# A change to a kernel

A Trainium2 kernel in Tile. Each change is traced through the code before it is run; then its result is given, and at the end why.

## The inputs

From the reference program:

~~~python
kernel_name = 'mk_hybrid_d1_jaxref_r8_52f1ac'
~~~

The reference program's inputs, by name, type and shape:

~~~text
L0_attn_a_x: float32 [1, 2048, 256]
L0_attn_a_Wq: float32 [256, 256]
L0_attn_a_bq: float32 [256]
L0_attn_a_Wk: float32 [64, 256]
L0_attn_a_bk: float32 [64]
L0_attn_a_Wv: float32 [64, 256]
L0_attn_a_bv: float32 [64]
L0_attn_a_Wo: float32 [256, 256]
L0_attn_a_bo: float32 [256]
L0_attn_b_Wq: float32 [256, 256]
L0_attn_b_Wk: float32 [256, 256]
L0_attn_b_Wv: float32 [256, 256]
L0_attn_b_Wo: float32 [256, 256]
L0_ffn_gate_W_packed: int32 [2048, 128]
L0_ffn_gate_scales: float32 [2048, 8]
L0_ffn_up_W_packed: int32 [2048, 128]
L0_ffn_up_scales: float32 [2048, 8]
L0_ffn_down_W_packed: int32 [256, 1024]
L0_ffn_down_scales: float32 [256, 64]
~~~

## The kernel

This version passes the check below. Lines that stand in the diff are not repeated here, as marked.

~~~python
from contextlib import ExitStack
import concourse.bass as bass
import concourse.tile as tile
from concourse import mybir
from concourse._compat import with_exitstack
from concourse.masks import make_identity
F32 = mybir.dt.float32
U8 = mybir.dt.uint8
U32 = mybir.dt.uint32
I32 = mybir.dt.int32
FP8 = mybir.dt.float8e4
AF = mybir.ActivationFunctionType
ALU = mybir.AluOpType
AX = mybir.AxisListType
PSUM = bass.MemoryType.PSUM
P = 128
S = 2048
D = 256
NH = 16
HD = 16
NKV = 4
NG = NH // 4
MLP = 2048
NFC = MLP // P
TB = 512
NB = S // TB
NT = TB // P
EPS = 1e-5
NEG = -3.0e38
QK_SCALE = HD ** -0.5
GELU_A = 0.044715
# ... lines 32 to 48 stand in the diff
    tc: tile.TileContext,
    x: bass.AP,
    wq_a: bass.AP,
    wk_a: bass.AP,
    wv_a: bass.AP,
    wo_a: bass.AP,
    bq: bass.AP,
    bk: bass.AP,
    bv: bass.AP,
    bo: bass.AP,
    wq_b: bass.AP,
    wk_b: bass.AP,
    wv_b: bass.AP,
    wo_b: bass.AP,
    gate_p: bass.AP,
    gate_s: bass.AP,
    up_p: bass.AP,
    up_s: bass.AP,
    down_p: bass.AP,
    down_s: bass.AP,
    rope_cos: bass.AP,
    rope_sin: bass.AP,
    out: bass.AP,
# ... lines 72 to 80 stand in the diff
        return psum.tile([P, 512], F32, tag="m", name="ps_m")
    xt = []
    for b in range(NB):
        xb = const.tile([P, NT, D], F32, tag=f"x{b}", name=f"x{b}")
        nc.sync.dma_start(
# ... lines 86 to 103 stand in the diff
        nc.scalar.dma_start(out=bqkv[:, at : at + n], in_=src.broadcast_to([P, n]))
    cos_t = const.tile([P, S // P, HD], F32, tag="cos", name="cos_t")
# ... lines 106 to 128 stand in the diff
    nc.gpsimd.memset(neg_half, -0.5)
# ... lines 130 to 150 stand in the diff
        return xn
    def dequant_steps(pool):
        def unpack(src, scale, lo, hi):
            q = pool.tile([P, TB], I32, tag="dq_q", name="dq_q")
            nc.sync.dma_start(out=q, in_=src) if len(src.shape) == 2 else nc.sync.dma_start(
                out=q.rearrange("p (c h) -> p c h", h=D), in_=src
            )
            s = pool.tile([P, TB], F32, tag="dq_s", name="dq_s")
            for r in range(8):
                rows = s[16 * r : 16 * (r + 1), :]
                row = scale(r)
                if len(row.shape) == 3:
                    rows = rows.rearrange("p (c h) -> p c h", h=D)
                nc.gpsimd.dma_start(out=rows, in_=row.broadcast_to(list(rows.shape)))
            b8 = pool.tile([P, TB], U8, tag="dq_b", name="dq_b")
            nc.gpsimd.tensor_copy(b8, q.bitcast(U8).rearrange("p (n k) -> p n k", k=4)[:, :, 0])
            w = b8.bitcast(U32)
            n = TB // 4
            mag, sgn = 0x1C1C1C1C, 0x80808080
            t = pool.tile([P, n], U32, tag="dq_t", name="dq_t")
            v = pool.tile([P, n], U32, tag="dq_v", name="dq_v")
            nc.vector.tensor_scalar(t, w, 2, mag, ALU.logical_shift_left, ALU.bitwise_and)
            nc.vector.tensor_scalar(v, w, 4, sgn, ALU.logical_shift_left, ALU.bitwise_and)
            el = pool.tile([P, n], U32, tag="dq_l", name="dq_l")
            nc.vector.tensor_tensor(el, t, v, ALU.bitwise_or)
            t2 = pool.tile([P, n], U32, tag="dq_t2", name="dq_t2")
            v2 = pool.tile([P, n], U32, tag="dq_v2", name="dq_v2")
            nc.vector.tensor_scalar(t2, w, 2, mag, ALU.logical_shift_right, ALU.bitwise_and)
            nc.vector.tensor_scalar(v2, w, sgn, None, ALU.bitwise_and)
            eh = pool.tile([P, n], U32, tag="dq_h", name="dq_h")
            nc.vector.tensor_tensor(eh, t2, v2, ALU.bitwise_or)
            for bits, to in ((el, lo), (eh, hi)):
                code, sc = bits.bitcast(FP8), s
                if len(to.shape) == 3:
                    code = code.rearrange("p (c h) -> p c h", h=D)
                    sc = sc.rearrange("p (c h) -> p c h", h=D)
                nc.vector.scalar_tensor_tensor(to, code, 64.0, sc, ALU.mult, ALU.mult)
        steps = []
        for k in range(MLP // TB):
            cols = slice(k * TB, (k + 1) * TB)
            for src, sc, w in ((gate_p, gate_s, wg), (up_p, up_s, wu)):
                steps.append(
                    lambda src=src, sc=sc, w=w, cols=cols: unpack(
                        src[:, cols], lambda r: sc[r : r + 1, cols], w[:, 0, cols], w[:, 1, cols]
                    )
                )
        d_p = down_p.rearrange("(c p) h -> p c h", p=P)
        d_s = down_s.rearrange("(c r) h -> r c h", r=8)
        for k in range(4):
            cc = slice(2 * k, 2 * k + 2)
            w = wd[:, 4 * k : 4 * k + 4, :].rearrange("p (c b) h -> p b c h", b=2)
            steps.append(
                lambda cc=cc, w=w: unpack(
                    d_p[:, cc, :], lambda r: d_s[r : r + 1, cc, :], w[:, 0], w[:, 1]
# ... lines 205 to 523 stand in the diff
    from concourse.bass_utils import run_bass_kernel_spmd
    def weight(name):
        return np.ascontiguousarray(np.asarray(inputs[name]).T)
    def row(name):
        return np.ascontiguousarray(inputs[name]).reshape(1, -1)
    def features(name):
        a = np.asarray(inputs[name]).T
        a = a.reshape(a.shape[0], MLP // 256, P, 2).transpose(0, 1, 3, 2)
        return np.ascontiguousarray(a).reshape(-1, MLP)
    inv_freq = np.float32(1.0) / np.float32(10000.0) ** (
        np.arange(0, HD, 2, dtype=np.float32) / np.float32(HD)
    )
    freqs = np.arange(S, dtype=np.float32)[:, None] * inv_freq[None, :]
    cos = np.repeat(np.cos(freqs), 2, axis=1)
    sin = np.stack((-np.sin(freqs), np.sin(freqs)), axis=-1).reshape(S, HD)
    a, b, f = "L0_attn_a_", "L0_attn_b_", "L0_ffn_"
    arrays = {
        "x": np.ascontiguousarray(inputs[a + "x"]).reshape(S, D),
        "wq_a": weight(a + "Wq"), "wk_a": weight(a + "Wk"), "wv_a": weight(a + "Wv"),
        "wo_a": weight(a + "Wo"),
        "bq": row(a + "bq"), "bk": row(a + "bk"), "bv": row(a + "bv"), "bo": row(a + "bo"),
        "wq_b": weight(b + "Wq"), "wk_b": weight(b + "Wk"), "wv_b": weight(b + "Wv"),
        "wo_b": weight(b + "Wo"),
        "gate_p": features(f + "gate_W_packed"), "gate_s": features(f + "gate_scales"),
        "up_p": features(f + "up_W_packed"), "up_s": features(f + "up_scales"),
        "down_p": weight(f + "down_W_packed"), "down_s": weight(f + "down_scales"),
        "rope_cos": np.ascontiguousarray(cos, dtype=np.float32),
        "rope_sin": np.ascontiguousarray(sin, dtype=np.float32),
    }
    nc = bacc.Bacc("TRN2", target_bir_lowering=False, num_devices=1)
    args = [
        nc.dram_tensor(name, v.shape, mybir.dt.from_np(v.dtype), kind="ExternalInput").ap()
        for name, v in arrays.items()
    ]
    args.append(nc.dram_tensor("out", (S, D), F32, kind="ExternalOutput").ap())
    with tile.TileContext(nc) as tc:
        tile_hybrid_layers(tc, *args)
    r = run_bass_kernel_spmd(nc, [arrays], core_ids=[0])
    return r.results[0]["out"].reshape(1, S, D)
~~~

## The check

Each version is built for the chip and then run in the instruction-level simulator with its race detector on. The run must end, and the outputs must be finite and agree with the reference within bounds. A version can fail by a data race, a semaphore race, a deadlock, NaN or inf, wrong values, a read of memory that it has not written, or a refusal by the build. The simulator fills memory that was never written with NaN and refuses most reads of bytes that still belong to an earlier tile. Tile gives a tile its slot at its first write; tiles of one tag take their slots in the order in which the code first writes them, while other ready work may be reordered; a deadlock over slots is found when the kernel is built. The race detector takes semaphore waits and drains, with what follows from them, as order. Queue order serves between TensorE's matmuls and transposes, except in the row-tile case below; on another engine it does not order a compute instruction's write after an earlier compute instruction's read, whatever the distance. It also counts as data races, when nothing orders them, two engines on one PSUM bank and 32-partition quadrant, reads included; two matmuls from different row tiles of one tiling mode into one bank and quadrant; and two Pool instructions in which different Q7 cores both read or both write the same 16 partitions, the cores being counted from each operand's start partition. A wait on an engine's compute instruction covers its earlier compute instructions. Most reads of SBUF or PSUM bytes last written under another tensor's name are refused, padding included.

## Change 1, to the kernel above

~~~diff
--- before.py
+++ after.py
@@ -32,17 +32,33 @@
 GELU_C = 0.7978845608028654
 VW = HD + 1
 V_PAD = 32 - VW
-def weave(main, side):
-    done = 0
-    for n, step in enumerate(main):
-        step()
-        want = (n + 1) * len(side) // len(main)
-        while done < want:
-            side[done]()
-            done += 1
-    while done < len(side):
-        side[done]()
-        done += 1
+def staged(stages, n):
+    return [
+        lambda f=f, i=at - k: f(i)
+        for at in range(n + len(stages) - 1)
+        for k, f in reversed(list(enumerate(stages)))
+        if 0 <= at - k < n
+    ]
+class Fill:
+    def __init__(self):
+        self.queue = []
+        self.ahead = 0.0
+    def add(self, pieces):
+        self.queue += pieces
+    def spend(self, cost):
+        self.ahead += cost
+        while self.queue and self.ahead >= self.queue[0][0]:
+            piece = self.queue.pop(0)
+            self.ahead -= piece[0]
+            piece[1]()
+        if not self.queue:
+            self.ahead = 0.0
+    def flush(self, upto=None):
+        while self.queue and (upto is None or any(p[2] == upto for p in self.queue)):
+            self.queue.pop(0)[1]()
+        self.ahead = 0.0
+    def left(self):
+        return sum(p[0] for p in self.queue)
 @with_exitstack
 def tile_hybrid_layers(
     ctx: ExitStack,
@@ -72,9 +88,12 @@
 ):
     nc = tc.nc
     const = ctx.enter_context(tc.tile_pool(name="const", bufs=1))
+    wts = ctx.enter_context(tc.tile_pool(name="wts", bufs=1))
     psum = ctx.enter_context(tc.tile_pool(name="psum", bufs=1, space=PSUM))
     def ps_s():
-        return psum.tile([P, 2, 512], F32, tag="s", name="ps_s", bufs=3)
+        return psum.tile([P, 2, 512], F32, tag="s", name="ps_s", bufs=2)
+    def ps_g():
+        return psum.tile([P, 512], F32, tag="g", name="ps_g", bufs=2)
     def ps_av():
         return psum.tile([P, 512], F32, tag="av", name="ps_av")
     def ps_m():
@@ -86,18 +105,18 @@
             out=xb, in_=x[b * TB : (b + 1) * TB, :].rearrange("(t p) d -> p t d", p=P)
         )
         xt.append(xb)
-    def load_w(parts, tag):
+    def load_w(parts, tag, queue):
         width = sum(w.shape[1] for w in parts)
-        t = const.tile([P, 2, width], F32, tag=tag, name=tag)
+        t = wts.tile([P, 2, width], F32, tag=tag, name=tag)
         at = 0
         for w in parts:
             n = w.shape[1]
-            nc.scalar.dma_start(
+            queue.dma_start(
                 out=t[:, :, at : at + n], in_=w.rearrange("(c p) n -> p c n", p=P)
             )
             at += n
         return t
-    wqkv_a = load_w([wq_a, wk_a, wv_a], "wqkv_a")
+    wqkv_a = load_w([wq_a, wk_a, wv_a], "wqkv", nc.scalar)
     bqkv = const.tile([P, D + 2 * 64], F32, tag="bqkv", name="bqkv")
     for src, at in ((bq, 0), (bk, D), (bv, D + 64)):
         n = src.shape[1]
@@ -106,23 +125,24 @@
     sin_t = const.tile([P, S // P, HD], F32, tag="sin", name="sin_t")
     nc.scalar.dma_start(out=cos_t, in_=rope_cos.rearrange("(t p) d -> p t d", p=P))
     nc.scalar.dma_start(out=sin_t, in_=rope_sin.rearrange("(t p) d -> p t d", p=P))
-    wo_a_t = load_w([wo_a], "wo_a")
+    wo_a_t = load_w([wo_a], "wo", nc.scalar)
     bo_t = const.tile([P, D], F32, tag="bo", name="bo_t")
     nc.scalar.dma_start(out=bo_t, in_=bo.broadcast_to([P, D]))
-    wqkv_b = load_w([wq_b, wk_b, wv_b], "wqkv_b")
-    wo_b_t = load_w([wo_b], "wo_b")
+    wqkv_t, wo_ts = {0: wqkv_a}, {0: wo_a_t}
+    def load_second():
+        wqkv_t[1] = load_w([wq_b, wk_b, wv_b], "wqkv", nc.sync)
     ident = const.tile([P, P], F32, tag="ident", name="ident")
     make_identity(nc, ident)
-    mask = const.tile([P, TB], F32, tag="mask", name="mask")
+    mask = const.tile([P, 1, P], F32, tag="mask", name="mask")
     nc.gpsimd.memset(mask, 0.0)
     nc.gpsimd.affine_select(
-        out=mask[:, TB - P :], in_=mask[:, TB - P :], pattern=[[-1, P]],
+        out=mask, in_=mask, pattern=[[0, 1], [-1, P]],
         compare_op=ALU.is_ge, fill=NEG, base=0, channel_multiplier=1,
     )
-    mask_k = const.tile([P, 2, P], F32, tag="mask_k", name="mask_k")
+    mask_k = const.tile([P, 1, P], F32, tag="mask_k", name="mask_k")
     nc.gpsimd.memset(mask_k, 0.0)
     nc.gpsimd.affine_select(
-        out=mask_k, in_=mask_k, pattern=[[0, 2], [1, P]],
+        out=mask_k, in_=mask_k, pattern=[[0, 1], [1, P]],
         compare_op=ALU.is_ge, fill=NEG, base=0, channel_multiplier=-1,
     )
     neg_half = const.tile([P, NT], F32, tag="neg_half", name="neg_half")
@@ -130,21 +150,38 @@
     wg = const.tile([P, 2, MLP], F32, tag="wg", name="wg")
     wu = const.tile([P, 2, MLP], F32, tag="wu", name="wu")
     wd = const.tile([P, NFC, D], F32, tag="wd", name="wd")
+    q_pad = const.tile([P, NT, NG, 4, 32], F32, tag="q_pad", name="q_pad")
+    nc.gpsimd.memset(q_pad, 0.0)
+    k_pads = []
+    for n in range(2):
+        k_pad = const.tile([P, NG, 4, 32], F32, tag=f"k_pad{n}", name=f"k_pad{n}")
+        nc.gpsimd.memset(k_pad, 0.0)
+        nc.gpsimd.memset(k_pad[:, :, :, HD : HD + 1], 1.0)
+        k_pads.append(k_pad)
+    vv = []
+    for b in range(NB):
+        v_b = const.tile([P, NT, NH * VW + V_PAD], F32, tag=f"v{b}", name=f"v{b}")
+        nc.gpsimd.memset(v_b, 0.0)
+        ones = v_b[:, :, : NH * VW].rearrange("p t (h c) -> p t h c", c=VW)
+        nc.gpsimd.memset(ones[:, :, :, HD : HD + 1], 1.0)
+        vv.append(v_b)
     small = ctx.enter_context(tc.tile_pool(name="small", bufs=2))
-    def layernorm_stats(xb):
-        stats = small.tile([P, NT, 6], F32, tag="stats", name="stats")
-        mv = small.tile([P, NT, 2], F32, tag="mv", name="mv")
-        for i in range(NT):
+    wk = ctx.enter_context(tc.tile_pool(name="wk", bufs=2))
+    def layernorm_stats(xb, tiles, tag):
+        stats = small.tile([P, NT, 6], F32, tag="stats" + tag, name="stats")
+        mv = small.tile([P, NT, 2], F32, tag="mv" + tag, name="mv")
+        for i in tiles:
             nc.vector.bn_stats(stats[:, i, :], xb[:, i, :])
             nc.vector.bn_aggr(mv[:, i, :], stats[:, i, :])
-        ve = small.tile([P, NT], F32, tag="ve", name="ve")
-        nc.vector.tensor_scalar(ve, mv[:, :, 1], EPS, None, ALU.add)
-        rstd = small.tile([P, NT], F32, tag="rstd", name="rstd")
-        nc.gpsimd.tensor_tensor(rstd, ve, neg_half, ALU.pow)
+        own = slice(tiles[0], tiles[-1] + 1)
+        ve = small.tile([P, NT], F32, tag="ve" + tag, name="ve")
+        nc.vector.tensor_scalar(ve[:, own], mv[:, own, 1], EPS, None, ALU.add)
+        rstd = small.tile([P, NT], F32, tag="rstd" + tag, name="rstd")
+        nc.gpsimd.tensor_tensor(rstd[:, own], ve[:, own], neg_half[:, own], ALU.pow)
         return mv, rstd
-    def normed(xb, i, stats):
+    def normed(xb, i, stats, tag):
         mv, rstd = stats
-        xn = small.tile([P, D], F32, tag="xn", name="xn", bufs=3)
+        xn = small.tile([P, D], F32, tag="xn" + tag, name="xn", bufs=1)
         nc.vector.tensor_scalar(
             xn, xb[:, i, :], mv[:, i, 0:1], rstd[:, i : i + 1], ALU.subtract, ALU.mult
         )
@@ -205,319 +242,362 @@
                 )
             )
         return steps
-    def attention(first, wqkv, wo_t, extra_steps):
-        kvh = NKV if first else NH
-        vw = kvh * VW + V_PAD
-        with ExitStack() as es:
-            kv = es.enter_context(tc.tile_pool(name="kv", bufs=1))
-            wk = es.enter_context(tc.tile_pool(name="wk", bufs=2))
-            extra = extra_steps(wk) if extra_steps else []
-            q_pad = kv.tile([P, NT, NG, 4, 32], F32, tag="q_pad", name="q_pad")
-            nc.gpsimd.memset(q_pad, 0.0)
-            k_pads = []
-            for n in range(2):
-                k_pad = kv.tile([P, NG, 4, 32], F32, tag=f"k_pad{n}", name=f"k_pad{n}")
-                nc.gpsimd.memset(k_pad, 0.0)
-                nc.gpsimd.memset(k_pad[:, :, :, HD : HD + 1], 1.0)
-                k_pads.append(k_pad)
-            kT, vv = [], []
-            for b in range(NB):
-                kT.append(kv.tile([P, NG, TB], F32, tag=f"kT{b}", name=f"kT{b}"))
-                v_b = kv.tile([P, NT, vw], F32, tag=f"v{b}", name=f"v{b}")
-                nc.gpsimd.memset(v_b, 0.0)
-                ones = v_b[:, :, : kvh * VW].rearrange("p t (h c) -> p t h c", c=VW)
-                nc.gpsimd.memset(ones[:, :, :, HD : HD + 1], 1.0)
-                vv.append(v_b)
-            q1T = {}
-            q2T = {}
-            att = {}
-            def prep_steps(b):
-                xb = xt[b]
-                held = {}
-                def begin():
-                    held["stats"] = layernorm_stats(xb)
-                    q1T[b] = wk.tile([P, NG, TB], F32, tag="q1T", name="q1T", bufs=1)
-                def project(i):
-                    xn = normed(xb, i, held["stats"])
-                    if first:
-                        nc.gpsimd.tensor_tensor(xb[:, i, :], xb[:, i, :], bo_t, ALU.add)
-                    pt = ps_m()
-                    for c in range(2):
-                        nc.tensor.transpose(
-                            pt[:, c * P : (c + 1) * P], xn[:, c * P : (c + 1) * P], ident
-                        )
-                    xnT = wk.tile([P, 2, P], F32, tag="xnT", name="xnT")
-                    nc.scalar.copy(xnT, pt[:, : 2 * P].rearrange("p (c t) -> p c t", c=2))
-                    width = wqkv.shape[2]
-                    k_pad = k_pads[i % 2]
-                    v_to = vv[b][:, i, : kvh * VW].rearrange("p (h c) -> p h c", c=VW)[:, :, :HD]
-                    q_to = q_pad[:, i].rearrange("p g j c -> p (g j) c")[:, :, :HD]
-                    if first:
-                        pq = ps_s()[:, 0, :]
-                        for c in range(2):
-                            nc.tensor.matmul(
-                                pq[:, :width], lhsT=xnT[:, c, :], rhs=wqkv[:, c, :],
-                                start=(c == 0), stop=(c == 1),
-                            )
-                        qkv = wk.tile([P, width], F32, tag="qkv", name="qkv")
-                        nc.vector.tensor_tensor(qkv, pq[:, :width], bqkv, ALU.add)
-                        nqk = NH + NKV
-                        qk = qkv[:, : nqk * HD].rearrange("p (h d) -> p h d", d=HD)
-                        t = b * NT + i
-                        cos_b = cos_t[:, t : t + 1, :].broadcast_to([P, nqk, HD])
-                        m1 = wk.tile([P, nqk, HD], F32, tag="m1", name="m1")
-                        nc.gpsimd.tensor_tensor(m1, qk, cos_b, ALU.mult)
-                        m2 = wk.tile([P, nqk, HD], F32, tag="m2", name="m2")
-                        pair = qk.rearrange("p h (f two) -> p h f two", two=2)
-                        m2p = m2.rearrange("p h (f two) -> p h f two", two=2)
-                        sin_p = sin_t[:, t : t + 1, :].rearrange("p h (f two) -> p h f two", two=2)
-                        for to, of in ((0, 1), (1, 0)):
-                            nc.gpsimd.tensor_tensor(
-                                m2p[:, :, :, to], pair[:, :, :, of],
-                                sin_p[:, :, :, to].broadcast_to([P, nqk, HD // 2]), ALU.mult,
-                            )
-                        nc.vector.tensor_tensor(q_to, m1[:, :NH, :], m2[:, :NH, :], ALU.add)
-                        k1, k2 = (
-                            m[:, NH:, :].unsqueeze(2).broadcast_to([P, NKV, 4, HD]) for m in (m1, m2)
-                        )
-                        nc.vector.tensor_tensor(k_pad[:, :, :, :HD], k1, k2, ALU.add)
-                        nc.scalar.copy(
-                            v_to, qkv[:, nqk * HD :].rearrange("p (h d) -> p h d", d=HD)
-                        )
-                    else:
-                        pt = ps_s()
-                        pq, pv = pt[:, 0, :], pt[:, 1, :]
-                        for c in range(2):
-                            nc.tensor.matmul(
-                                pq, lhsT=xnT[:, c, :], rhs=wqkv[:, c, : 2 * D],
-                                start=(c == 0), stop=(c == 1),
-                            )
-                        for c in range(2):
-                            nc.tensor.matmul(
-                                pv[:, :D], lhsT=xnT[:, c, :], rhs=wqkv[:, c, 2 * D :],
-                                start=(c == 0), stop=(c == 1),
-                            )
-                        heads = pq.rearrange("p (h d) -> p h d", d=HD)
-                        nc.vector.tensor_copy(q_to, heads[:, :NH, :])
-                        nc.scalar.copy(
-                            k_pad.rearrange("p g j c -> p (g j) c")[:, :, :HD], heads[:, NH:, :]
-                        )
-                        nc.scalar.copy(v_to, pv[:, :D].rearrange("p (h d) -> p h d", d=HD))
-                def turn(i):
-                    toks = slice(i * P, (i + 1) * P)
-                    for of, to, pt in (
-                        (k_pads[i % 2], kT[b], ps_m()), (q_pad[:, i], q1T[b], ps_s()[:, 0, :])
-                    ):
-                        for g in range(NG):
-                            nc.tensor.transpose(
-                                pt[:, g * P : (g + 1) * P],
-                                of[:, g].rearrange("p j c -> p (j c)"), ident,
-                            )
-                        nc.scalar.copy(to[:, :, toks], pt.rearrange("p (g t) -> p g t", g=NG))
-                steps = [begin]
-                for i in range(NT):
-                    steps += [lambda i=i: project(i), lambda i=i: turn(i)]
-                return steps
-            def max_steps(b, g):
-                held = {}
-                def begin():
-                    held["mx"] = wk.tile([P, NT, 4, NB], F32, tag="mx", name="mx")
-                def scores(i, c):
-                    w = TB if c < b else (i + 1) * P
-                    pts = [ps_s(), ps_s()]
-                    for j in range(4):
-                        rows = slice(32 * j, 32 * j + HD)
-                        nc.tensor.matmul(
-                            pts[j // 2][:, j % 2, :w],
-                            lhsT=q1T[b][rows, g, i * P : (i + 1) * P],
-                            rhs=kT[c][rows, g, :w], start=True, stop=True,
-                        )
-                    to = held["mx"][:, i, :, c]
-                    if c < b:
-                        for pr in range(2):
-                            nc.vector.tensor_reduce(
-                                to[:, 2 * pr : 2 * pr + 2], pts[pr], AX.X, ALU.max
-                            )
-                    else:
-                        for j in range(4):
-                            junk = wk.tile([P, TB], F32, tag="junk", name="junk", bufs=1)
-                            nc.vector.tensor_tensor_reduce(
-                                out=junk[:, :w], in0=pts[j // 2][:, j % 2, :w],
-                                in1=mask[:, TB - w :], scale=1.0, scalar=NEG,
-                                op0=ALU.add, op1=ALU.max, accum_out=to[:, j : j + 1],
-                            )
-                def end():
-                    nc.vector.tensor_reduce(
-                        q_pad[:, :, g, :, HD], held["mx"][:, :, :, : b + 1], AX.X, ALU.max,
-                        negate=True,
-                    )
-                    pt = ps_m()
-                    for i in range(NT):
-                        nc.tensor.transpose(
-                            pt[:, i * P : (i + 1) * P],
-                            q_pad[:, i, g].rearrange("p j c -> p (j c)"), ident,
-                        )
-                    q2T[b, g] = wk.tile([P, TB], F32, tag="q2T", name="q2T")
-                    nc.scalar.copy(q2T[b, g], pt)
-                return (
-                    [begin]
-                    + [lambda i=i, c=c: scores(i, c) for i in range(NT) for c in range(b + 1)]
-                    + [end]
-                )
-            def value_steps(b, g):
-                nk = NT * (b + 1)
-                held = {"pending": None}
-                def begin():
-                    held["av"] = ps_av()
-                def values():
-                    kt, q0, es_ = held["pending"]
-                    for j in range(4):
-                        h = g if first else 4 * g + j
-                        nc.tensor.matmul(
-                            held["av"][32 * j : 32 * j + 32, q0:],
-                            lhsT=vv[kt // NT][:, kt % NT, h * VW : h * VW + 32],
-                            rhs=es_[j // 2][:, j % 2, q0:],
-                            start=(kt == 0), stop=(kt == nk - 1),
-                        )
-                def key_tile(kt):
-                    q0 = max(0, kt - NT * b) * P
-                    es_ = []
-                    pts = [ps_s(), ps_s()]
-                    for j in range(4):
-                        rows = slice(32 * j, 32 * j + HD + 1)
-                        nc.tensor.matmul(
-                            pts[j // 2][:, j % 2, q0:],
-                            lhsT=kT[kt // NT][rows, g, (kt % NT) * P : (kt % NT + 1) * P],
-                            rhs=q2T[b, g][rows, q0:], start=True, stop=True,
-                        )
-                    for pt in pts:
-                        if kt >= NT * b:
-                            nc.vector.tensor_tensor(
-                                pt[:, :, q0 : q0 + P], pt[:, :, q0 : q0 + P], mask_k, ALU.add
-                            )
-                        e = wk.tile([P, 2, TB], F32, tag="e", name="e", bufs=4)
-                        nc.scalar.activation(e[:, :, q0:], pt[:, :, q0:], AF.Exp, scale=QK_SCALE)
-                        es_.append(e)
-                    if held["pending"] is not None:
-                        values()
-                    held["pending"] = (kt, q0, es_)
-                def end():
-                    values()
-                    o = wk.tile([P, TB], F32, tag="o", name="o")
-                    nc.scalar.copy(o, held["av"])
-                    pt = ps_m()
-                    for i in range(NT):
-                        nc.tensor.transpose(
-                            pt[:, i * P : (i + 1) * P], o[:, i * P : (i + 1) * P], ident
-                        )
-                    heads = pt.rearrange("p (t j c) -> p t j c", t=NT, c=32)
-                    rec = wk.tile([P, NT, 4], F32, tag="rec", name="rec")
-                    nc.vector.reciprocal(rec, heads[:, :, :, HD])
-                    if g == 0:
-                        att[b] = wk.tile([P, NT, NG, 4, HD], F32, tag="att", name="att", bufs=1)
+    kT, q1T, q2T, att = {}, {}, {}, {}
+    def qkv_steps(layer, b):
+        first = layer == 0
+        wqkv = wqkv_t[layer]
+        kvh = NH if layer else NKV
+        xb = xt[b]
+        held = {}
+        def begin():
+            held["stats"] = layernorm_stats(xb, range(NT), "a")
+            nc.gpsimd.memset(q_pad[:, :, :, :, HD : HD + 1], 0.0)
+            q1T[layer, b] = wk.tile([P, NG, TB], F32, tag="q1T", name="q1T", bufs=1)
+            kT[layer, b] = wk.tile([P, NG, TB], F32, tag="kT", name="kT", bufs=4)
+        def norm(i):
+            held["xn", i] = normed(xb, i, held["stats"], "a")
+            if first:
+                nc.gpsimd.tensor_tensor(xb[:, i, :], xb[:, i, :], bo_t, ALU.add)
+        def turn_x(i):
+            xn = held["xn", i]
+            pt = ps_m()
+            for c in range(2):
+                nc.tensor.transpose(pt[:, c * P : (c + 1) * P], xn[:, c * P : (c + 1) * P], ident)
+            xnT = wk.tile([P, 2, P], F32, tag="xnT", name="xnT", bufs=1)
+            nc.scalar.copy(xnT, pt[:, : 2 * P].rearrange("p (c t) -> p c t", c=2))
+            held["xnT", i] = xnT
+        def project(i):
+            xnT = held["xnT", i]
+            width = wqkv.shape[2]
+            k_pad = k_pads[i % 2]
+            v_to = vv[b][:, i, : kvh * VW].rearrange("p (h c) -> p h c", c=VW)[:, :, :HD]
+            q_to = q_pad[:, i].rearrange("p g j c -> p (g j) c")[:, :, :HD]
+            if first:
+                pq = ps_s()[:, 0, :]
+                for c in range(2):
+                    nc.tensor.matmul(
+                        pq[:, :width], lhsT=xnT[:, c, :], rhs=wqkv[:, c, :],
+                        start=(c == 0), stop=(c == 1),
+                    )
+                qkv = wk.tile([P, width], F32, tag="qkv", name="qkv", bufs=1)
+                nc.vector.tensor_tensor(qkv, pq[:, :width], bqkv, ALU.add)
+                nqk = NH + NKV
+                qk = qkv[:, : nqk * HD].rearrange("p (h d) -> p h d", d=HD)
+                t = b * NT + i
+                cos_b = cos_t[:, t : t + 1, :].broadcast_to([P, nqk, HD])
+                m1 = wk.tile([P, nqk, HD], F32, tag="m1", name="m1", bufs=1)
+                nc.gpsimd.tensor_tensor(m1, qk, cos_b, ALU.mult)
+                m2 = wk.tile([P, nqk, HD], F32, tag="m2", name="m2", bufs=1)
+                pair = qk.rearrange("p h (f two) -> p h f two", two=2)
+                m2p = m2.rearrange("p h (f two) -> p h f two", two=2)
+                sin_p = sin_t[:, t : t + 1, :].rearrange("p h (f two) -> p h f two", two=2)
+                for to, of in ((0, 1), (1, 0)):
+                    nc.gpsimd.tensor_tensor(
+                        m2p[:, :, :, to], pair[:, :, :, of],
+                        sin_p[:, :, :, to].broadcast_to([P, nqk, HD // 2]), ALU.mult,
+                    )
+                held["m", i] = m1, m2
+                nc.scalar.copy(v_to, qkv[:, nqk * HD :].rearrange("p (h d) -> p h d", d=HD))
+            else:
+                pt = ps_s()
+                pq, pv = pt[:, 0, :], pt[:, 1, :]
+                for c in range(2):
+                    nc.tensor.matmul(
+                        pq, lhsT=xnT[:, c, :], rhs=wqkv[:, c, : 2 * D],
+                        start=(c == 0), stop=(c == 1),
+                    )
+                for c in range(2):
+                    nc.tensor.matmul(
+                        pv[:, :D], lhsT=xnT[:, c, :], rhs=wqkv[:, c, 2 * D :],
+                        start=(c == 0), stop=(c == 1),
+                    )
+                heads = pq.rearrange("p (h d) -> p h d", d=HD)
+                nc.vector.tensor_copy(q_to, heads[:, :NH, :])
+                nc.scalar.copy(
+                    k_pad.rearrange("p g j c -> p (g j) c")[:, :, :HD], heads[:, NH:, :]
+                )
+                nc.scalar.copy(v_to, pv[:, :D].rearrange("p (h d) -> p h d", d=HD))
+        def rotate(i):
+            if first:
+                m1, m2 = held["m", i]
+                q_to = q_pad[:, i].rearrange("p g j c -> p (g j) c")[:, :, :HD]
+                nc.vector.tensor_tensor(q_to, m1[:, :NH, :], m2[:, :NH, :], ALU.add)
+                k1, k2 = (m[:, NH:, :].unsqueeze(2).broadcast_to([P, NKV, 4, HD]) for m in (m1, m2))
+                nc.vector.tensor_tensor(k_pads[i % 2][:, :, :, :HD], k1, k2, ALU.add)
+        def turn(of, to, pt, i):
+            toks = slice(i * P, (i + 1) * P)
+            for g in range(NG):
+                nc.tensor.transpose(
+                    pt[:, g * P : (g + 1) * P], of[:, g].rearrange("p j c -> p (j c)"), ident
+                )
+            nc.scalar.copy(to[:, :, toks], pt.rearrange("p (g t) -> p g t", g=NG))
+        def turn_k(i):
+            turn(k_pads[i % 2], kT[layer, b], ps_m(), i)
+        def turn_q(i):
+            turn(q_pad[:, i], q1T[layer, b], ps_s()[:, 0, :], i)
+        return [begin] + staged([norm, turn_x, project, rotate, turn_k, turn_q], NT)
+    def max_steps(layer, b, g):
+        held = {}
+        def begin():
+            held["mx"] = wk.tile([P, NT, 4, NB], F32, tag="mx", name="mx")
+        def scores(i, c):
+            w = TB if c < b else (i + 1) * P
+            pts = [ps_s(), ps_s()]
+            for j in range(4):
+                rows = slice(32 * j, 32 * j + 32)
+                nc.tensor.matmul(
+                    pts[j // 2][:, j % 2, :w],
+                    lhsT=q1T[layer, b][rows, g, i * P : (i + 1) * P],
+                    rhs=kT[layer, c][rows, g, :w], start=True, stop=True,
+                )
+            to = held["mx"][:, i, :, c]
+            for pr, pt in enumerate(pts):
+                if c == b:
                     nc.vector.tensor_tensor(
-                        att[b][:, :, g], heads[:, :, :, :HD],
-                        rec.unsqueeze(3).broadcast_to([P, NT, 4, HD]), ALU.mult,
-                    )
-                return [begin] + [lambda kt=kt: key_tile(kt) for kt in range(nk)] + [end]
-            def out_steps(b):
-                def project(i):
-                    flat = att[b][:, i].rearrange("p g j c -> p (g j c)")
-                    pt = ps_m()
-                    for c in range(2):
-                        nc.tensor.transpose(
-                            pt[:, c * P : (c + 1) * P], flat[:, c * P : (c + 1) * P], ident
-                        )
-                    aT = wk.tile([P, 2, P], F32, tag="aT", name="aT")
-                    nc.scalar.copy(aT, pt[:, : 2 * P].rearrange("p (c t) -> p c t", c=2))
-                    po = ps_s()[:, 0, :]
-                    for c in range(2):
-                        nc.tensor.matmul(
-                            po[:, :D], lhsT=aT[:, c, :], rhs=wo_t[:, c, :],
-                            start=(c == 0), stop=(c == 1),
-                        )
-                    nc.vector.tensor_tensor(xt[b][:, i, :], po[:, :D], xt[b][:, i, :], ALU.add)
-                return [lambda i=i: project(i) for i in range(NT)]
-            units = [(b, g) for b in range(NB) for g in range(NG)]
-            for step in prep_steps(0) + max_steps(0, 0):
-                step()
-            per_unit = -(-len(extra) // (len(units) // 2))
-            for n, (b, g) in enumerate(units):
-                side = []
-                if g == 0 and b > 0:
-                    side += out_steps(b - 1)
-                side += extra[n * per_unit : (n + 1) * per_unit]
-                if n + 1 < len(units):
-                    nb, ng = units[n + 1]
-                    if nb > b:
-                        side += prep_steps(nb)
-                    side += max_steps(nb, ng)
-                weave(value_steps(b, g), side)
-            for step in out_steps(NB - 1):
-                step()
-    def mlp(last):
-        with tc.tile_pool(name="ff", bufs=2) as ff:
-            xnT = {}
-            def prep_steps(b):
-                held = {}
-                def begin():
-                    held["stats"] = layernorm_stats(xt[b])
-                    xnT[b] = ff.tile([P, 2, TB], F32, tag="xnT", name="xnT")
-                def turn(i):
-                    xn = normed(xt[b], i, held["stats"]).rearrange("p (f two) -> p two f", two=2)
-                    pt = ps_m()
-                    for c in range(2):
-                        nc.tensor.transpose(pt[:, c * P : (c + 1) * P], xn[:, c, :], ident)
-                    nc.scalar.copy(
-                        xnT[b][:, :, i * P : (i + 1) * P],
-                        pt[:, : 2 * P].rearrange("p (c t) -> p c t", c=2),
-                    )
-                return [begin] + [lambda i=i: turn(i) for i in range(NT)]
-            for step in prep_steps(0):
-                step()
-            for b in range(NB):
-                inter = ff.tile([P, NFC, TB], F32, tag="inter", name="inter")
-                def features(fc, b=b, inter=inter):
-                    pt = ps_s()
-                    for k, w in ((0, wg), (1, wu)):
-                        for c in range(2):
-                            nc.tensor.matmul(
-                                pt[:, k, :], lhsT=w[:, c, fc * P : (fc + 1) * P],
-                                rhs=xnT[b][:, c, :], start=(c == 0), stop=(c == 1),
-                            )
-                    gate, up = pt[:, 0, :], pt[:, 1, :]
-                    sq = ff.tile([P, TB], F32, tag="sq", name="sq")
-                    nc.scalar.activation(sq, gate, AF.Square)
-                    po = ff.tile([P, TB], F32, tag="po", name="po")
-                    nc.gpsimd.tensor_scalar(po, sq, GELU_A, 1.0, ALU.mult, ALU.add)
-                    u = ff.tile([P, TB], F32, tag="u", name="u")
-                    nc.vector.tensor_tensor(u, gate, po, ALU.mult)
-                    th = ff.tile([P, TB], F32, tag="th", name="th")
-                    nc.scalar.activation(th, u, AF.Tanh, scale=GELU_C)
-                    a = ff.tile([P, TB], F32, tag="a", name="a")
-                    nc.vector.scalar_tensor_tensor(a, th, 1.0, gate, ALU.add, ALU.mult)
-                    nc.vector.scalar_tensor_tensor(
-                        inter[:, fc, :], a, 0.5, up, ALU.mult, ALU.mult
-                    )
-                weave(
-                    [lambda fc=fc: features(fc) for fc in range(NFC)],
-                    prep_steps(b + 1) if b + 1 < NB else [],
-                )
-                for i in range(NT):
-                    po = ps_m() if i % 2 else ps_av()
-                    for fc in range(NFC):
-                        nc.tensor.matmul(
-                            po[:, :D], lhsT=inter[:, fc, i * P : (i + 1) * P], rhs=wd[:, fc, :],
-                            start=(fc == 0), stop=(fc == NFC - 1),
-                        )
-                    nc.vector.tensor_tensor(xt[b][:, i, :], po[:, :D], xt[b][:, i, :], ALU.add)
-                    if last:
-                        r = (b * NT + i) * P
-                        nc.sync.dma_start(out=out[r : r + P, :], in_=xt[b][:, i, :])
-    attention(True, wqkv_a, wo_a_t, dequant_steps)
-    mlp(False)
-    attention(False, wqkv_b, wo_b_t, None)
-    mlp(True)
+                        pt[:, :, w - P : w], pt[:, :, w - P : w],
+                        mask.broadcast_to([P, 2, P]), ALU.add,
+                    )
+                nc.vector.tensor_reduce(
+                    to[:, 2 * pr : 2 * pr + 2], pt[:, :, :w], AX.X, ALU.max
+                )
+        def gather():
+            nc.vector.tensor_reduce(
+                q_pad[:, :, g, :, HD], held["mx"][:, :, :, : b + 1], AX.X, ALU.max, negate=True
+            )
+        def turn():
+            pt = ps_m()
+            for i in range(NT):
+                nc.tensor.transpose(
+                    pt[:, i * P : (i + 1) * P], q_pad[:, i, g].rearrange("p j c -> p (j c)"), ident
+                )
+            q2T[layer, b, g] = wk.tile([P, TB], F32, tag="q2T", name="q2T")
+            nc.scalar.copy(q2T[layer, b, g], pt)
+        return (
+            [begin]
+            + [lambda i=i, c=c: scores(i, c) for i in range(NT) for c in range(b + 1)]
+            + [gather]
+        ), turn
+    def value_steps(layer, b, g):
+        nk = NT * (b + 1)
+        held = {"pending": None}
+        def values():
+            kt, q0, es_ = held["pending"]
+            if kt == 0:
+                held["av"] = ps_av()
+            for j in range(4):
+                h = 4 * g + j if layer else g
+                nc.tensor.matmul(
+                    held["av"][32 * j : 32 * j + 32, q0:],
+                    lhsT=vv[kt // NT][:, kt % NT, h * VW : h * VW + 32],
+                    rhs=es_[j // 2][:, j % 2, q0:],
+                    start=(kt == 0), stop=(kt == nk - 1),
+                )
+        def key_tile(kt):
+            q0 = max(0, kt - NT * b) * P
+            es_ = []
+            pts = [ps_s(), ps_s()]
+            for j in range(4):
+                rows = slice(32 * j, 32 * j + 32)
+                nc.tensor.matmul(
+                    pts[j // 2][:, j % 2, q0:],
+                    lhsT=kT[layer, kt // NT][rows, g, (kt % NT) * P : (kt % NT + 1) * P],
+                    rhs=q2T[layer, b, g][rows, q0:], start=True, stop=True,
+                )
+            for pt in pts:
+                if kt >= NT * b:
+                    nc.vector.tensor_tensor(
+                        pt[:, :, q0 : q0 + P], pt[:, :, q0 : q0 + P],
+                        mask_k.broadcast_to([P, 2, P]), ALU.add,
+                    )
+                e = wk.tile([P, 2, TB], F32, tag="e", name="e", bufs=4)
+                nc.scalar.activation(e[:, :, q0:], pt[:, :, q0:], AF.Exp, scale=QK_SCALE)
+                es_.append(e)
+            if held["pending"] is not None:
+                values()
+            held["pending"] = (kt, q0, es_)
+        def end():
+            values()
+            o = wk.tile([P, TB], F32, tag="o", name="o", bufs=1)
+            nc.scalar.copy(o, held["av"])
+            held["o"] = o
+        def divide():
+            o = held["o"]
+            pt = ps_m()
+            for i in range(NT):
+                nc.tensor.transpose(pt[:, i * P : (i + 1) * P], o[:, i * P : (i + 1) * P], ident)
+            heads = pt.rearrange("p (t j c) -> p t j c", t=NT, c=32)
+            rec = wk.tile([P, NT, 4], F32, tag="rec", name="rec")
+            nc.vector.reciprocal(rec, heads[:, :, :, HD])
+            if g == 0:
+                att[layer, b] = wk.tile([P, NT, NG, 4, HD], F32, tag="att", name="att", bufs=1)
+            nc.vector.tensor_tensor(
+                att[layer, b][:, :, g], heads[:, :, :, :HD],
+                rec.unsqueeze(3).broadcast_to([P, NT, 4, HD]), ALU.mult,
+            )
+        costs = [(TB - max(0, kt - NT * b) * P) / TB for kt in range(nk)]
+        return [lambda kt=kt: key_tile(kt) for kt in range(nk)], costs, end, divide
+    def out_steps(layer, b):
+        held = {}
+        if layer not in wo_ts:
+            wo_ts[layer] = load_w([wo_b], "wo", nc.sync)
+        wo_t = wo_ts[layer]
+        def turn(i):
+            flat = att[layer, b][:, i].rearrange("p g j c -> p (g j c)")
+            pt = ps_m()
+            for c in range(2):
+                nc.tensor.transpose(pt[:, c * P : (c + 1) * P], flat[:, c * P : (c + 1) * P], ident)
+            aT = wk.tile([P, 2, P], F32, tag="aT", name="aT", bufs=1)
+            nc.scalar.copy(aT, pt[:, : 2 * P].rearrange("p (c t) -> p c t", c=2))
+            held[i] = aT
+        def project(i):
+            po = ps_s()[:, 0, :]
+            for c in range(2):
+                nc.tensor.matmul(
+                    po[:, :D], lhsT=held[i][:, c, :], rhs=wo_t[:, c, :],
+                    start=(c == 0), stop=(c == 1),
+                )
+            nc.vector.tensor_tensor(xt[b][:, i, :], po[:, :D], xt[b][:, i, :], ALU.add)
+        return staged([turn, project], NT)
+    def mlp_pieces(layer, b, half):
+        tiles = range(half * (NT // 2), (half + 1) * (NT // 2))
+        n = TB // 2
+        held = {}
+        def begin():
+            held["stats"] = layernorm_stats(xt[b], tiles, "f")
+            held["xnT"] = wk.tile([P, 2, n], F32, tag="ff_x", name="ff_x", bufs=1)
+            held["inter"] = wk.tile([P, NFC, n], F32, tag="inter", name="inter", bufs=1)
+        def norm(i):
+            held["xn", i] = normed(xt[b], tiles[i], held["stats"], "f")
+        def turn(i):
+            xn = held["xn", i].rearrange("p (f two) -> p two f", two=2)
+            pt = ps_m()
+            for c in range(2):
+                nc.tensor.transpose(pt[:, c * P : (c + 1) * P], xn[:, c, :], ident)
+            nc.scalar.copy(
+                held["xnT"][:, :, i * P : (i + 1) * P],
+                pt[:, : 2 * P].rearrange("p (c t) -> p c t", c=2),
+            )
+        def product(w, f2):
+            pt = ps_g()
+            for k in range(2):
+                fc = 2 * f2 + k
+                for c in range(2):
+                    nc.tensor.matmul(
+                        pt[:, k * n : (k + 1) * n], lhsT=w[:, c, fc * P : (fc + 1) * P],
+                        rhs=held["xnT"][:, c, :], start=(c == 0), stop=(c == 1),
+                    )
+            return pt
+        def inter(f2):
+            return held["inter"][:, 2 * f2 : 2 * f2 + 2, :].rearrange("p k t -> p (k t)")
+        def gate(f2):
+            pt = product(wg, f2)
+            gs = wk.tile([P, TB], F32, tag="gs", name="gs")
+            nc.scalar.copy(gs, pt)
+            cube = wk.tile([P, TB], F32, tag="cube", name="cube", bufs=1)
+            nc.gpsimd.tensor_tensor(cube, gs, gs, ALU.mult)
+            nc.gpsimd.tensor_scalar(cube, cube, GELU_A, 1.0, ALU.mult, ALU.add)
+            held["gate", f2] = gs, cube
+        def up(f2):
+            pt = product(wu, f2)
+            gs, cube = held["gate", f2]
+            nc.vector.scalar_tensor_tensor(inter(f2), gs, 0.5, pt, ALU.mult, ALU.mult)
+            nc.vector.tensor_tensor(gs, cube, gs, ALU.mult)
+            nc.scalar.activation(gs, gs, AF.Tanh, scale=GELU_C)
+        def join(f2):
+            nc.vector.scalar_tensor_tensor(
+                inter(f2), held["gate", f2][0], 1.0, inter(f2), ALU.add, ALU.mult
+            )
+        def down(i, part):
+            if part == 0:
+                held["po"] = ps_g()
+            po, t = held["po"], tiles[i]
+            for fc in range(4 * part, 4 * part + 4):
+                nc.tensor.matmul(
+                    po[:, :D], lhsT=held["inter"][:, fc, i * P : (i + 1) * P], rhs=wd[:, fc, :],
+                    start=(fc == 0), stop=(fc == NFC - 1),
+                )
+            if part == 3:
+                nc.vector.tensor_tensor(xt[b][:, t, :], po[:, :D], xt[b][:, t, :], ALU.add)
+                if layer == 1:
+                    r = (b * NT + t) * P
+                    nc.sync.dma_start(out=out[r : r + P, :], in_=xt[b][:, t, :])
+        pieces = [(0.1, begin)]
+        pieces += [(0.15, f) for f in staged([norm, turn], NT // 2)]
+        steps = staged([gate, up, join], NFC // 2)
+        pieces += [(3.6 * (NFC // 2) / len(steps), f) for f in steps]
+        for i in range(NT // 2):
+            for part in range(4):
+                pieces.append((1.8, lambda i=i, part=part: down(i, part)))
+        return [(c, f, (layer, b)) for c, f in pieces]
+    class Slices:
+        def __init__(self):
+            self.all = wk.tile([P, NFC * TB // 2], F32, tag="inter", name="dq", bufs=1)
+            self.at, self.known = 0, {}
+        def tile(self, shape, dtype, tag, name):
+            words = shape[1] * mybir.dt.size(dtype) // 4
+            places = self.known.setdefault(tag, [])
+            if len(places) < 2:
+                places.append(self.at)
+                self.at += words
+                at = places[-1]
+            else:
+                at = places[0]
+                places.reverse()
+            part = self.all[:, at : at + words]
+            return part if dtype == F32 else part.bitcast(dtype)
+    units = [(l, b, g) for l in range(2) for b in range(NB) for g in range(NG)]
+    extra = dequant_steps(Slices())
+    per_unit = -(-len(extra) // NG)
+    fill = Fill()
+    to_come = sum(p[0] for p in mlp_pieces(0, 0, 0)) * 2 * (2 * NB - 1)
+    steps_to_come = sum(sum(value_steps(*u)[1]) for u in units[NG:])
+    steps, turn = max_steps(*units[0])
+    for step in qkv_steps(0, 0) + steps + [turn]:
+        step()
+    late = []
+    for n, (l, b, g) in enumerate(units):
+        side, late = late, []
+        if g == 0 and n > 0:
+            pl, pb, _ = units[n - 1]
+            side += out_steps(pl, pb)
+            side.append(
+                lambda pl=pl, pb=pb: fill.add(mlp_pieces(pl, pb, 0) + mlp_pieces(pl, pb, 1))
+            )
+        side += extra[n * per_unit : (n + 1) * per_unit]
+        turn = None
+        if n + 1 < len(units):
+            nl, nb, ng = units[n + 1]
+            if (nl, nb) != (l, b):
+                if nl == 1:
+                    side.append(lambda nb=nb: fill.flush(upto=(0, nb)))
+                side += qkv_steps(nl, nb)
+                if (nl, nb) == (0, NB - 1):
+                    side.append(load_second)
+            steps, turn = max_steps(nl, nb, ng)
+            side += steps
+        tiles, costs, end, divide = value_steps(l, b, g)
+        done = 0
+        for k, tile_step in enumerate(tiles):
+            tile_step()
+            want = min(len(side), -(-(k + 1) * len(side) // max(1, len(tiles) - 1)))
+            while done < want:
+                side[done]()
+                done += 1
+            if n >= NG:
+                before = fill.left()
+                fill.spend(to_come / steps_to_come * costs[k])
+                to_come -= before - fill.left()
+                steps_to_come = max(1.0, steps_to_come - costs[k])
+        if turn:
+            turn()
+        end()
+        late = [divide]
+    for step in late + out_steps(1, NB - 1):
+        step()
+    fill.flush()
+    for half in range(2):
+        for piece in mlp_pieces(1, NB - 1, half):
+            piece[1]()
 def kernel(**inputs):
     import numpy as np
     import concourse.bacc as bacc
~~~

### Trace

1. The diff, in order.
- `weave` gives way to `staged` (skewed emission) and `Fill` (a cost-driven queue).
- New pool `wts`. PSUM tag `s` drops from 3 to 2 bufs, and tag `g` is added with 2.
- `load_w` takes a queue. Tags `wqkv` and `wo` are shared by both layers, with bufs=1.
- `mask` and `mask_k` become [P,1,P]. `q_pad`, `k_pads` and `vv` move to `const`, at full width for both layers.
- Layernorm takes tile ranges and tags; `xn` goes to one buffer.
- Attention and MLP are flattened over 32 units. `kT` has bufs=4, scores use 32 rows, and the MLP runs in half blocks.
- `Slices` carves the dequant scratch out of tag `inter`.

2. PSUM: `s` is 2 × 2 banks, `g` is 2, `av` 1 and `m` 1, which makes 8 × 2 KiB. The Trainium skill's PSUM page gives 8 banks, so this fits exactly.

3. SBUF, bytes per partition, padded to 32.
- const: x 16384, bqkv 1536, cos and sin 2048, bo 1024, ident and two masks 1536, neg_half 32, wg/wu/wd 49152, q_pad 8192, k_pads 4096, v 4×4608=18432. Sum 102432.
- wts: 6144+2048=8192.
- small: stats 384, mv, ve and rstd 384, two xn 2048. Sum 2816.
- wk: xnT 1024, qkv 1536, m1 and m2 2560, q1T 8192, kT 32768, mx 512, q2T 4096, e 16384, o 2048, rec 128, att 4096, aT 1024, ff_x 2048, inter 16384, gs 4096, cube 2048. Sum 98944.
- Total 212384. The Trainium skill's SBUF page gives about 208 KiB usable, or 212992. It fits with a few hundred bytes left, which is thin.

4. `Slices`: does the carving overrun 4096 words? dq_q and dq_s take 512 words each, dq_b takes 512·1/4=128, and six U32 tiles take 128 each: 1920, doubled 3840. The third call on a tag returns `places[0]` and reverses, so the fourth returns the other. Twelve extra steps at `per_unit` 3 are all emitted in units 0 to 3. Spending starts at `if n >= NG`, and the first mlp pieces are added in unit 4. The tile under `inter` is thus finished with before `up(0)` first writes the next one.

5. Do all side steps run? For nk=4, `want` reaches len(side) at k=2; for nk=16, at k=14. All are emitted inside their unit.

6. One-buffer tags under `staged`. For qkv the order is norm0; turn_x0, norm1; project0, turn_x1, norm2; rotate0, project1, turn_x2, norm3; turn_k0, rotate1, project2, turn_x3. Every rewrite of `xn`, `xnT`, `m1` or `m2` follows its last reader in code order. `k_pads[0]` is rewritten by project2 (layer 1) after turn_k0, and by rotate2 (layer 0) later still. aT alternates turn and project. gs has two buffers, and gate2 comes after join0; cube is rewritten by gate1 after up0. No slot waits on a reader written later.

7. Can the fifth `kT` deadlock? `kT[1,0]` takes the slot of `kT[0,0]` at turn_k0, in unit 15 = (0,3,3). The side there has 1+1+25+6=33 steps and turn_k0 is index 13. `want` is ceil((k+1)·33/15), which reaches 14 at k=5. `kT[0,0]` is read by key tiles 0 to 3 only, all emitted by then, and the layer 0 maxima are done. It closes.

8. In the same unit, layer 1's `project(0)` overwrites `vv[0][:, 0]`. It is index 6, emitted after key_tile(2), while `values` for kt=0 was emitted in key_tile(1). project1 is index 10, after key_tile(4); the read of row 1 was in key_tile(2). Later rows lag further. The old values are read first in code order, so Tile's tracking protects them.

9. Shared weights: `load_second` follows `qkv_steps(0,3)` in unit 11, and `wqkv_t[1]` is looked up first at unit 15. `wo_b` is loaded when `out_steps(1,0)` is built at n=20, after `out_steps(0,3)` was emitted in unit 16. Both slots hand over cleanly.

10. Scores now contract over 32 rows: could row 16 spoil the maxima? `begin` memsets q_pad column HD to 0 before the turn into q1T, and `gather` rewrites it only after all turn_q steps of that block. k column 16 is 1, so the product is zero. Rows 17 to 31 are zero from the const memsets. For value scores, row 16 gives −max·1. The last block's `turn` over q_pad for (b,3) ran at the end of unit (b,2), before the memset. The values hold.

11. The mask: p − col ≥ 0 keeps 0, so keys after the query get NEG on columns w−P to w. The in-place add has one PSUM input and one SBUF input, which VectorE allows; the reduction over `[:, :, :w]` reads only written columns.

12. PSUM conflicts: j=0..3 go to four separate banks, one row tile each, and reuse waits on the slot's readers. `values` writes four quadrants of `av`, each opened by its own start at kt=0. In `product`, the k=1 start clears bits of the whole bank, as the Trainium skill's PSUM page says, but the k=0 group is already complete and its data stays. `down` holds one `g` tile across four parts, and no other `g` request falls between them in the FIFO queue.

13. Layer 0 value width: head 3 reads columns 51 to 82, of which 68 upward are memset zeros. These reach only output rows beyond HD, which are discarded and finite.

14. MLP arithmetic: inter = 0.5·g·up, gs = tanh(c·g(1+a·g²)), join gives (gs+1)·inter. That is the former product. Feature index 2·f2+k matches the flattened columns. mv, ve and rstd are read only within `own`.

15. Residual order: `fill.flush(upto=(0, nb))` precedes `qkv_steps(1, nb)`; mlp pieces enter only after that block's out steps; the last block's halves follow `fill.flush()`. `divide` heads the next unit's side, before out_steps and before the next `end` rewrites `o`. All output rows are stored.

16. Calls such as `mask.broadcast_to` and `mybir.dt.size` rest on the builder; nothing printed speaks against them. The riskiest access is the reuse of `kT` and `vv` across layers in unit 15, closed by `want`, which emits the rewrites after the old readers. The thin SBUF margin remains the main doubt. The forecast is a pass.

Verdict before the run: it passes the check (chance of passing: 76 in 100).

### Result

The version passed the check. It also gave the right result on a Trainium2 chip.

## Why change 1 passed

A near version produced NaN or inf:

~~~text
NonfiniteError: dt.float32@ps_s_328_set:[[1024, 128], [1, 1024]]_acted has 3 nonfinite elements, 0.002288818359375%
~~~

From that version to this one:

~~~diff
--- before.py
+++ after.py
@@ -140,4 +140,10 @@
         compare_op=ALU.is_ge, fill=NEG, base=0, channel_multiplier=1,
     )
+    mask_k = const.tile([P, 1, P], F32, tag="mask_k", name="mask_k")
+    nc.gpsimd.memset(mask_k, 0.0)
+    nc.gpsimd.affine_select(
+        out=mask_k, in_=mask_k, pattern=[[0, 1], [1, P]],
+        compare_op=ALU.is_ge, fill=NEG, base=0, channel_multiplier=-1,
+    )
     neg_half = const.tile([P, NT], F32, tag="neg_half", name="neg_half")
     nc.gpsimd.memset(neg_half, -0.5)
@@ -399,12 +405,11 @@
                 )
             for pt in pts:
+                if kt >= NT * b:
+                    nc.vector.tensor_tensor(
+                        pt[:, :, q0 : q0 + P], pt[:, :, q0 : q0 + P],
+                        mask_k.broadcast_to([P, 2, P]), ALU.add,
+                    )
                 e = wk.tile([P, 2, TB], F32, tag="e", name="e", bufs=4)
                 nc.scalar.activation(e[:, :, q0:], pt[:, :, q0:], AF.Exp, scale=QK_SCALE)
-                if kt >= NT * b:
-                    nc.gpsimd.affine_select(
-                        out=e[:, :, q0 : q0 + P], in_=e[:, :, q0 : q0 + P],
-                        pattern=[[0, 2], [1, P]], compare_op=ALU.is_ge, fill=0.0, base=0,
-                        channel_multiplier=-1,
-                    )
                 es_.append(e)
             if held["pending"] is not None:
~~~

The easiest place to break is the order of mask and exponential on the diagonal key tiles. The subtracted maximum in `q_pad[:, :, g, :, HD]` comes from masked scores, so it bounds only keys that a query may see. A later key's score can exceed it without limit.

In `key_tile`, `mask_k.broadcast_to([P, 2, P])` is added before `AF.Exp`. It pushes those scores to about -3.0e38, and the exponential gives 0.

The near version exponentiated first and zeroed `e` afterwards with `affine_select`. Its message names the `acted` result from a `ps_s` tile as nonfinite: 3 of 128 × 1024 elements, which is 0.0022888%. Width 1024 means `q0` is 0; a diagonal tile there is `kt == NT * b`. With `QK_SCALE` 0.25, a masked score about 355 above the maximum overflows fp32. The message gives no positions, but before the activation the two versions differ only by `mask_k`, which is zero except on masked keys, and this version passes; so those 3 elements are masked keys. The later fill cannot help, since the nonfinite check met the activation's result itself.

The rule comes from the code's arithmetic and the message. The kernel before the change also masked before the exponential; this change keeps that order and shrinks `mask_k` from [P, 2, P] to [P, 1, P], broadcast over the pair.

The trace in hindsight. The forecast was right. On recount, 212384 bytes, 33 side steps, index 13 for `turn_k0` and 3840 scratch words all hold.

Steps 7 to 10 decided it, closing the reuse of `kT` and `vv` and the zeroed row 16. Step 11 checked only `mask` in the maxima; no step asked whether `mask_k` precedes `AF.Exp`, the place where the near version broke.

The result settles step 3's thin SBUF margin and step 16's doubt over `broadcast_to` and `mybir.dt.size`.

To carry over. When a change reshapes or moves a causal mask in a softmax whose maximum covers only the visible keys, check that the mask is added before the exponential; zeroing afterwards comes too late for an overflow.
